# A change to a kernel

A Trainium2 kernel in raw Bass for eight cores. Each change is traced through the code before it is run; then its result is given, and at the end why.

## The inputs

From the reference program:

~~~python
kernel_name = 'mk_prb_d1_jaxref_1024_72dfa4'
~~~

The reference program's inputs, by name, type and shape, before any split over the cores:

~~~text
L0_attn_x: float32 [4, 4096, 1024]
L0_attn_qkv_w: float32 [1024, 3072]
L0_attn_qkv_b: float32 [3072]
L0_attn_rq_w: float32 [1024, 256]
L0_attn_rq_b: float32 [256]
L0_attn_rkv_w: float32 [1024, 512]
L0_attn_rkv_b: float32 [512]
L0_attn_rout_w: float32 [256, 1024]
L0_attn_rout_b: float32 [1024]
L0_attn_out_w: float32 [1024, 1024]
L0_attn_out_b: float32 [1024]
L0_attn_gl_w: float32 [64, 1]
L0_attn_gr_w: float32 [64, 1]
L0_ffn_w_gate: float32 [4096, 1024]
L0_ffn_w_up: float32 [4096, 1024]
L0_ffn_w_down: float32 [1024, 4096]
~~~

## The kernel

This version passes the check below. Parts that the changes do not touch are left out, as marked.

~~~python
import numpy as np
import ml_dtypes
from contextlib import ExitStack
import concourse.bass as bass
import concourse.mybir as mybir
from concourse.bass_utils import run_bass_kernel_spmd
from concourse.alu_op_type import AluOpType as Alu
F32 = mybir.dt.float32
BF16 = mybir.dt.bfloat16
F16 = mybir.dt.float16
I16 = mybir.dt.int16
FP8 = mybir.dt.float8e4
AFT = mybir.ActivationFunctionType
AX = mybir.AxisListType
D = 1024
S = 4096
B = 4
NH = 16
HD = 64
WIN = 128
LD = 256
LH = 4
NLAT = 64
INNER = 4096
T = 2048
NT = 16
NEG = -1.0e9
C_H = 12609024.0
H_OFF = 1536.0
EPS = 1e-5
ARENA0 = 23552
ARENA_CAP = 229376
NXB = 9
def build_nc():
    nc = bass.Bass("TRN2", target_bir_lowering=False)
    def din(name, shape, dt=F32):
        return nc.dram_tensor(name, list(shape), dt, kind="ExternalInput").ap()
# ... lines 38 to 53 left out
    outb_in = din("outb_in", [128, D])
    glgr_in = din("glgr_in", [128, 2, HD])
    identb_in = din("identb_in", [128, 128], BF16)
    identh_in = din("identh_in", [128, 128], F16)
# ... lines 58 to 61 left out
    y = nc.dram_tensor("y", [T, D], F32, kind="ExternalOutput").ap()
    xq_scr = nc.dram_tensor("xq_scr", [NT, 128, D], BF16, kind="Internal").ap()
    attn_scr = nc.dram_tensor("attn_scr", [NT, 128, D], F32, kind="Internal").ap()
    def nbytes(shape, dt):
        size = 1 if dt == FP8 else 2 if dt in (BF16, F16) else 4
        return int(np.prod(shape[1:])) * size
    def AT(name, shape, dt, off):
        assert off % 32 == 0, (name, off)
        assert off + nbytes(shape, dt) <= ARENA_CAP - ARENA0, name
        t = nc.alloc_sbuf_tensor_at(name, list(shape), dt, offset=ARENA0 + off)
        return t.ap()
    cursor = [0]
    def NEXT(name, shape, dt):
        off = cursor[0]
        cursor[0] = (off + nbytes(shape, dt) + 31) // 32 * 32
        return AT(name, shape, dt, off)
    identb = NEXT("identb", [128, 128], BF16)
    identh = NEXT("identh", [128, 128], F16)
    sxr = NEXT("sxr", [128, NT], F32)
    gsc = NEXT("gsc", [128, NT], F32)
    usc = NEXT("usc", [128, NT], F32)
    wsc = NEXT("wsc", [128, 8], F32)
    absS = NEXT("absS", [128, 96], F32)
    stt = NEXT("stt", [128, 4], F32)
    wrow = NEXT("wrow", [128, 4], F32)
    onesf = NEXT("onesf", [128, 130], F32)
    am = NEXT("am", [128, 1], F32)
    t1 = NEXT("t1", [128, 1], F32)
    t3 = NEXT("t3", [128, 1], F32)
    hmax = NEXT("hmax", [128, 128], F32)
    sh_t = NEXT("sh_t", [128, 4], F32)
    dsc_t = NEXT("dsc_t", [128, 4], F32)
    F0 = cursor[0]
    lmask_t = NEXT("lmask_t", [128, 3, 128], BF16)
    latmask_t = NEXT("latmask_t", [128, 16, 64], BF16)
    bins = NEXT("bins", [128, 2], F32)
    qkb = NEXT("qkb", [128, 16], F32)
    rqb = NEXT("rqb", [128, 2], F32)
    rkvb = NEXT("rkvb", [128, 4], F32)
    vb = NEXT("vb", [128, D], F32)
    routb = NEXT("routb", [128, D], F32)
    glgr = NEXT("glgr", [128, 2, HD], F32)
    bvg = NEXT("bvg", [128, NH], F32)
    rbg = NEXT("rbg", [128, NH], F32)
    XN = NEXT("XN", [128, 17, 8, 128], BF16)
    Wqkv = NEXT("Wqkv", [128, 8, 3 * D], BF16)
    Wrq = NEXT("Wrq", [128, 8, LD], BF16)
    Wvg = NEXT("Wvg", [128, 8, NH], BF16)
    Wout = NEXT("Wout", [128, 8, D], BF16)
    RVO = NEXT("RVO", [128, 2, D], BF16)
    RVOg = NEXT("RVOg", [128, 2, NH], BF16)
    ROLL0 = cursor[0]
    q_fm = NEXT("q_fm", [128, 2, 8, 128], BF16)
    rq_fm = NEXT("rq_fm", [128, 2, 128], BF16)
    rkz = NEXT("rkz", [128, 2, 2, 64], BF16)
    k_fm = NEXT("k_fm", [128, 3, 8, 128], BF16)
    vext = NEXT("vext", [128, 3, NH, 66], BF16)
    P = NEXT("P", [128, 2, 4, 256], BF16)
    PT = NEXT("PT", [128, 2, 8, 128], BF16)
    lsf = NEXT("lsf", [128, 4, 64], F32)
    lpb = NEXT("lpb", [128, 256], BF16)
    lpT = NEXT("lpT", [128, 2, 128], BF16)
    slabA = NEXT("slabA", [128, 4, 1024], F32)
    ROLL1 = cursor[0]
    AVs = NEXT("AVs", [128, NH, 66], F32)
    rem = NEXT("rem", [128, D], F32)
    m1 = NEXT("m1", [128, D], BF16)
    m2 = NEXT("m2", [128, D], BF16)
    mixT = NEXT("mixT", [128, 8, 128], BF16)
    OB0 = cursor[0]
    obuf = NEXT("obuf", [128, 2, D], F32)
    XR0 = cursor[0]
    xres = NEXT("xres", [128, 2, D], F32)
    smax = NEXT("smax", [128, 2, 4], F32)
    lm = NEXT("lm", [128, 4], F32)
    lr = NEXT("lr", [128, 4], F32)
    rs = NEXT("rs", [128, NH], F32)
    zt = NEXT("zt", [128, NH], F32)
    et = NEXT("et", [128, NH], F32)
    ga = NEXT("ga", [128, NH], F32)
    gb = NEXT("gb", [128, NH], F32)
    rgl = NEXT("rgl", [128, NH], F32)
    bst = NEXT("bst", [128, 5, 2, 6], F32)
    mvv = NEXT("mvv", [128, 2, 5, 2], F32)
    ve = NEXT("ve", [128, 2, 5], F32)
    sd = NEXT("sd", [128, 2, 5], F32)
    r0 = NEXT("r0", [128, 5], F32)
    tt = NEXT("tt", [128, 5], F32)
    rr = NEXT("rr", [128, 2, 5], F32)
    nm = NEXT("nm", [128, 2, 5], F32)
    amx = NEXT("amx", [128, 5], F32)
    amn = NEXT("amn", [128, 5], F32)
    sq = NEXT("sq", [128, 2, 5], F32)
    xb = AT("xb", [128, NXB, D], F32, ROLL0)
    xnb = AT("xnb", [128, 3, D], BF16, ROLL0 + 4096 * NXB)
    assert ROLL0 + 4096 * NXB + 6144 <= ROLL1
    xqt = AT("xqt", [128, 4, D], BF16, XR0)
    wtmp = AT("wtmp", [128, NH, HD], F32, ROLL1)
    rkvw = AT("rkvw", [128, 8, 2 * LD], BF16, OB0)
    CX0 = OB0 - 3 * 2048 - 4096
    Wrout = AT("Wrout", [128, 2, D], BF16, CX0)
    pooled = AT("pooled", [128, D], BF16, CX0 + 4096)
    pooledT = AT("pooledT", [128, 8, 64], BF16, CX0 + 6144)
    rvz = AT("rvz", [128, 2, 2, 64], BF16, CX0 + 8192)
    poolz = AT("poolz", [128, 196], BF16, CX0 + 8192 + 512)
    WG = AT("WG", [128, 8, INNER], FP8, F0)
    WU = AT("WU", [128, 8, INNER], FP8, F0 + 32768)
    WD = AT("WD", [128, 32, D], FP8, F0 + 65536)
    H = AT("H", [128, 3, INNER], F32, F0 + 98304)
    XQ = AT("XQ", [128, 4, 8, 128], BF16, F0 + 147456)
    slab = AT("slab", [128, 4, 2048], F32, F0 + 155648)
    xh = AT("xh", [128, 2, 32, 128], BF16, F0 + 155648)
    atl = AT("atl", [128, 2, D], F32, F0 + 172032)
    yb = AT("yb", [128, 2, D], F32, F0 + 180224)
    sg_sb = AT("sg_sb", [128, 2, 512], F32, F0 + 188416)
    outb = AT("outb", [128, D], F32, F0 + 192512)
    psum = nc.alloc_psum_tensor("psum", [128, 4096], F32).ap()
    pb = [psum[:, 512 * i:512 * i + 512] for i in range(8)]
    pd = psum[:, 2048:3072]
    es = ExitStack()
    def sem(name):
        return es.enter_context(nc.semaphore(name))
    def sem2(name):
        return [sem(name + "0"), sem(name + "1")]
    pe_done = sem("pe_done")
    act_done = sem("act_done")
    dve_done = sem("dve_done")
    pool_done = sem("pool_done")
    def stage_start(e, n):
        e.wait_ge(pe_done, n)
        e.wait_ge(act_done, n)
        e.wait_ge(dve_done, n)
        e.wait_ge(pool_done, n)
    def stage_end(e, own):
        e.drain().then_inc(own, 1)
# ... lines 197 to 216 left out
    wq_in = sem("wq_in")
    gd_step = sem("gd_step")
    GROUPS = [list(range(0, 5))] + [list(range(a, a + 4))
                                    for a in range(5, 33, 4)]
    NG = len(GROUPS)
    def x_src(j):
        if j == 0:
            return x_halo[:, :]
        if j <= NT:
            return x_own[128 * (j - 1):128 * j, :]
        return x_other[128 * (j - 17):128 * (j - 16), :]
    def is_own(j):
        return 1 <= j <= NT
    def sp_ln(e):
        e.dma_start(out=identb[:, :], in_=identb_in[:, :]).then_inc(ident_in, 16)
        e.dma_start(out=identh[:, :], in_=identh_in[:, :]).then_inc(ident_in, 16)
        e.dma_start(out=poolz[:, :], in_=poolz_in[:, :]).then_inc(ident_in, 16)
        for j in range(33):
# ... lines 235 to 246 left out
            if j == 8:
                for dst, src in [
                    (lmask_t[:, :, :], lmask[:, :, :]),
                    (latmask_t[:, :, :], latmask[:, :, :]),
# ... lines 251 to 254 left out
                ]:
                    e.dma_start(out=dst, in_=src).then_inc(const_in, 16)
    def dve_ln(e):
        n = 0
# ... lines 259 to 261 left out
        for g, js in enumerate(GROUPS):
# ... lines 263 to 278 left out
            e.tensor_scalar(out=ve[:, b, 0:m], in0=mvv[:, b, 0:m, 1],
                            scalar1=EPS, scalar2=None,
                            op0=Alu.add).then_inc(ve_ready, 1)
            for k in own:
                e.tensor_scalar(out=xb[:, js[k] % NXB, :],
# ... lines 284 to 298 left out
            e.tensor_scalar(out=tt[:, 0:m], in0=tt[:, 0:m], scalar1=-0.5,
                            scalar2=1.5, op0=Alu.mult,
                            op1=Alu.add).then_inc(ln_step, 1)
            n += 1
            e.wait_ge(ln_step, n)
# ... lines 304 to 312 left out
            if own:
                lo, hi = own[0], own[-1] + 1
                t0 = js[lo] - 1
                for k in range(lo, hi):
                    e.wait_ge(z_ready, js[k])
                    inst = e.reduce_max(amx[:, k:k + 1],
                                        xb[:, js[k] % NXB, :], axis=AX.X,
                                        apply_absolute_value=True)
                inst.then_inc(ln_step, 1)
                n += 1
# ... lines 323 to 345 left out
        def x_copy(j):
            e.wait_ge(xt_mm, j + 1)
            e.copy(XN[:, j, :, :].rearrange("p a n -> p (a n)"),
                   pb[j % 4].bitcast(BF16)).then_inc(x_evac, 1)
        def xq_copy(i):
            e.wait_ge(xqt_mm, i + 1)
            if i >= 4:
                e.wait_ge(xq_out[i % 4], 16 * (i // 4))
            e.activation(out=xqt[:, i % 4, :], in_=pb[6 + i % 2].bitcast(F16),
                         func=AFT.Copy, bias=-H_OFF).then_inc(xq_evac, 1)
# ... lines 356 to 391 left out
    def pe_ln(e):
        e.wait_ge(ident_in, 48)
        for g, js in enumerate(GROUPS):
            for j in js:
                e.wait_ge(xn_ready, j + 1)
                if j <= NT:
# ... lines 398 to 400 left out
                    for c in range(8):
                        sl = slice(128 * c, 128 * c + 128)
                        inst = e.transpose(bank[:, sl], xnb[:, j % 3, sl],
                                           identb[:, :])
                    inst.then_inc(xt_mm, 1)
                if j == 0:
# ... lines 407 to 428 left out
    def pool_ln(e):
# ... lines 430 to 445 left out
        for r in range(10):
            if r < 8:
                row, dst = Wqkv[:, r, 2048:3072], Wvg[:, r, :]
            else:
                row, dst = (vb, routb)[r - 8][:, :], (bvg, rbg)[r - 8][:, :]
            if n:
                e.wait_ge(gd_step, n)
            e.tensor_tensor(
                out=wtmp[:, :, :],
                in0=row.rearrange("p (h d) -> p h d", h=NH),
                in1=glgr[:, 1 if r == 9 else 0, :].unsqueeze(1).broadcast_to(
                    [128, NH, HD]), op=Alu.mult).then_inc(gd_step, 1)
            n += 1
            for w in (32, 16, 8, 4, 2, 1):
                e.wait_ge(gd_step, n)
                out = wtmp[:, :, 0:w] if w > 1 else dst.unsqueeze(2)
                e.tensor_tensor(out=out, in0=wtmp[:, :, 0:w],
                                in1=wtmp[:, :, w:2 * w],
                                op=Alu.add).then_inc(gd_step, 1)
                n += 1
        e.wait_ge(wq_in, 16 * 6)
# ... lines 467 to 508 left out
    e_gate = sem("e_gate")
    m1_done = sem("m1_done")
    m2_done = sem("m2_done")
    mt_mm = sem("mt_mm")
    mt_evac = sem("mt_evac")
    o_mm = sem("o_mm")
    o_evac = sem("o_evac")
    o_out = sem2("o_out")
    def s_view(p):
        return psum[:, 1024 * p:1024 * p + 1024].rearrange(
            "p (b h j) -> p h b j", b=2, h=4)
# ... lines 520 to 535 left out
    def pe_attn(e):
        def qk_chunk(bank, col, half, j):
            for oc in range(4):
                c0 = col + 512 * half + 128 * oc
                for kk in range(8):
                    inst = e.matmul(bank[:, 128 * oc:128 * oc + 128],
                                    Wqkv[:, kk, c0:c0 + 128], XN[:, j, kk, :],
                                    start=(kk == 0), stop=(kk == 7))
            return inst
        def v_chunk(bank, half, j):
            c0 = 2048 + 512 * half
            for kk in range(8):
                inst = e.matmul(bank[:, :], XN[:, j, kk, :],
                                Wqkv[:, kk, c0:c0 + 512],
                                start=(kk == 0), stop=(kk == 7))
            return inst
        def vgate_chunk(bank, j):
            for kk in range(8):
                inst = e.matmul(bank[:, 256:272], XN[:, j, kk, :],
                                Wvg[:, kk, :], start=(kk == 0),
                                stop=(kk == 7))
            return inst
        def rq_chunk(bank, j):
            for oc in range(2):
                for kk in range(8):
                    inst = e.matmul(bank[:, 128 * oc:128 * oc + 128],
                                    Wrq[:, kk, 128 * oc:128 * oc + 128],
                                    XN[:, j, kk, :], start=(kk == 0),
                                    stop=(kk == 7))
            return inst
        def scores(t, hh):
            for p in range(2):
                e.matmul(pb[2 * p][:, :], identb[:, :],
                         lmask_t[:, 0, :].unsqueeze(1).broadcast_to(
                             [128, 4, 128]), start=True, stop=False)
                e.matmul(pb[2 * p + 1][:, :], identb[:, :],
                         lmask_t[:, 2 if t == 0 else 1, :].unsqueeze(
                             1).broadcast_to([128, 4, 128]),
                         start=True, stop=False)
            for i in range(4):
                oc = 4 * hh + i
                sl = slice(128 * i, 128 * i + 128)
                for kc in range(2):
                    for p in range(2):
                        rows = slice(64 * p, 64 * p + 64)
                        inst = e.matmul(pb[2 * p + kc][:, sl],
                                        q_fm[rows, t % 2, oc, :],
                                        k_fm[rows, (t + 1 - kc) % 3, oc, :],
                                        start=False, stop=(i == 3))
            inst.then_inc(s_mm, 1)
        def p_turn(t, g):
            bank = pb[4].bitcast(BF16)
            for i in range(4):
                for kc in range(2):
                    o = 128 * (2 * i + kc)
                    inst = e.transpose(bank[:, o:o + 128],
                                       P[:, g % 2, i, 128 * kc:128 * kc + 128],
                                       identb[:, :])
            inst.then_inc(t_mm, 1)
        def values(t, g):
            for i in range(4):
                h = 8 * (g // 2) + 2 * i + g % 2
                for kc in range(2):
                    inst = e.matmul(pb[5][:, 66 * i:66 * i + 66],
                                    PT[:, g % 2, 2 * i + kc, :],
                                    vext[:, (t + 1 - kc) % 3, h, :],
                                    start=(kc == 0), stop=(kc == 1))
            inst.then_inc(a_mm, 1)
        def remote(half):
            for pair in range(2):
                inst = e.matmul(pb[6 + half][:, :], lpT[:, pair, :],
                                RVO[:, pair, 512 * half:512 * half + 512],
                                start=(pair == 0), stop=(pair == 1))
            inst.then_inc(r_mm, 1)
# ... lines 610 to 614 left out
        for c in range(8):
            inst = e.transpose(bank[:, 64 * c:64 * c + 64],
                               pooled[0:64, 128 * c:128 * c + 128],
                               identb[0:64, 0:64])
        inst.then_inc(pl_tr, 1)
        e.wait_ge(k_evac, 1)
# ... lines 621 to 633 left out
        e.wait_ge(v_evac, 2)
        qk_chunk(pb[7], 1024, 0, 1).then_inc(k_mm, 1)
        e.wait_ge(rq_evac, 1)
        qk_chunk(pb[6], 1024, 1, 1).then_inc(k_mm, 1)
        e.wait_ge(rkz_ready, 1)
        for pair in range(2):
            for half in range(2):
                inst = e.matmul(pb[2 * pair + half][:, :], rvz[:, pair, :, :],
                                Wrout[:, pair, 512 * half:512 * half + 512],
                                start=True, stop=True)
        inst.then_inc(rvo_mm, 1)
        e.wait_ge(k_evac, 3)
        qk_chunk(pb[7], 0, 0, 1).then_inc(q_mm, 1)
        e.wait_ge(k_evac, 4)
        qk_chunk(pb[6], 0, 1, 1).then_inc(q_mm, 1)
        e.wait_ge(q_evac, 1)
        v_chunk(pb[7], 0, 1).then_inc(v_mm, 1)
        e.wait_ge(q_evac, 2)
        v_chunk(pb[6], 1, 1).then_inc(v_mm, 1)
        e.wait_ge(v_evac, 3)
        rq_chunk(pb[7], 1)
        vgate_chunk(pb[7], 1).then_inc(rq_mm, 1)
        for t in range(NT + 1):
            now = t < NT
            nxt = t + 1 < NT
            prev = t >= 1
            if now:
                e.wait_ge(q_evac, 2 * t + 2)
                e.wait_ge(k_evac, 2 * t + 4)
                if prev:
                    e.wait_ge(ex_done, 4 * t)
                else:
                    e.wait_ge(rvo_ready, 1)
                scores(t, 0)
                e.wait_ge(rq_evac, t + 2)
                e.wait_ge(v_evac, 2 * t + 4)
                e.wait_ge(r_evac, 2 * t)
                e.matmul(pb[6][:, 0:256], identb[:, :],
                         latmask_t[:, t, :].unsqueeze(1).broadcast_to(
                             [128, 4, 64]), start=True, stop=False)
                for oc in range(2):
                    inst = e.matmul(pb[6][:, 128 * oc:128 * oc + 128],
                                    rq_fm[:, oc, :], rkz[:, oc, :, :],
                                    start=False, stop=(oc == 1))
                inst.then_inc(ls_mm, 1)
            if nxt:
                qk_chunk(pb[7], 1024, 0, t + 2).then_inc(k_mm, 1)
                e.wait_ge(lsub, t + 1)
                qk_chunk(pb[6], 1024, 1, t + 2).then_inc(k_mm, 1)
            if now:
                e.wait_ge(ex_done, 4 * t + 1)
                e.wait_ge(pt_evac, 4 * t)
                p_turn(t, 0)
            if nxt:
                e.wait_ge(k_evac, 2 * t + 5)
                qk_chunk(pb[7], 0, 0, t + 2).then_inc(q_mm, 1)
            if now:
                e.wait_ge(ex_done, 4 * t + 2)
                e.wait_ge(pt_evac, 4 * t + 1)
                p_turn(t, 1)
                e.wait_ge(a_evac, 4 * t)
                values(t, 0)
                scores(t, 1)
            if prev:
                e.wait_ge(m1_done, t)
                e.wait_ge(m2_done, t)
                for half in range(2):
                    if half == 0 and nxt:
                        e.wait_ge(k_evac, 2 * t + 6)
                    elif half == 0 and now:
                        e.wait_ge(lsub, t + 1)
                    elif half == 0:
                        e.wait_ge(r_evac, 2 * t)
                    elif nxt:
                        e.wait_ge(q_evac, 2 * t + 3)
                    else:
                        e.wait_ge(rq_evac, t + 2)
                    for c in range(4):
                        f = slice(512 * half + 128 * c,
                                  512 * half + 128 * c + 128)
                        dst = pb[6 + half][:, 128 * c:128 * c + 128]
                        e.matmul(dst, m1[:, f], identb[:, :],
                                 start=True, stop=False)
                        inst = e.matmul(dst, m2[:, f], identb[:, :],
                                        start=False, stop=True)
                    inst.then_inc(mt_mm, 1)
            if now:
                e.wait_ge(pt_evac, 4 * t + 2)
                e.wait_ge(a_evac, 4 * t + 1)
                values(t, 1)
                e.wait_ge(lnorm, t + 1)
                bank = pb[4].bitcast(BF16)
                e.transpose(bank[:, 0:128], lpb[:, 0:128], identb[:, :])
                e.transpose(bank[:, 128:256], lpb[:, 128:256],
                            identb[:, :]).then_inc(lt_mm, 1)
            if nxt:
                if prev:
                    e.wait_ge(mt_evac, 2 * t - 1)
                else:
                    e.wait_ge(k_evac, 2 * t + 6)
                qk_chunk(pb[6], 0, 1, t + 2).then_inc(q_mm, 1)
            if prev:
                e.wait_ge(mt_evac, 2 * t)
                for half in range(2):
                    if half == 1 and nxt:
                        e.wait_ge(q_evac, 2 * t + 4)
                    for kk in range(8):
                        inst = e.matmul(pb[7 - half][:, :], mixT[:, kk, :],
                                        Wout[:, kk,
                                             512 * half:512 * half + 512],
                                        start=(kk == 0), stop=(kk == 7))
                    inst.then_inc(o_mm, 1)
            if now:
                e.wait_ge(ex_done, 4 * t + 3)
                e.wait_ge(lt_evac, t + 1)
                p_turn(t, 2)
            if nxt:
                if prev:
                    e.wait_ge(o_evac, 2 * t - 1)
                else:
                    e.wait_ge(q_evac, 2 * t + 3)
                v_chunk(pb[7], 0, t + 2).then_inc(v_mm, 1)
            if now:
                if prev:
                    e.wait_ge(o_evac, 2 * t)
                else:
                    e.wait_ge(q_evac, 2 * t + 4)
                remote(0)
                e.wait_ge(ex_done, 4 * t + 4)
                e.wait_ge(pt_evac, 4 * t + 3)
                p_turn(t, 3)
                e.wait_ge(a_evac, 4 * t + 2)
                values(t, 2)
                if nxt:
                    e.wait_ge(v_evac, 2 * t + 5)
                else:
                    e.wait_ge(o_evac, 2 * t - 1)
                remote(1)
            if nxt:
                e.wait_ge(r_evac, 2 * t + 1)
                v_chunk(pb[6], 1, t + 2).then_inc(v_mm, 1)
            if now:
                e.wait_ge(pt_evac, 4 * t + 4)
                e.wait_ge(a_evac, 4 * t + 3)
                values(t, 3)
                e.wait_ge(r_evac, 2 * t + 2)
                if nxt:
                    rq_chunk(pb[7], t + 2)
                    vgate_chunk(pb[7], t + 2)
                for pair in range(2):
# ... lines 784 to 788 left out
        e.matmul(pb[4][0:1, 0:3], onesf[:, 0:1], stt[:, 0:3],
                 start=True, stop=True).then_inc(abs_tot, 1)
        e.wait_ge(abs_row, 1)
        e.matmul(pb[5][:, 0:3], onesf[0:1, 1:129], wrow[0:1, 0:3],
                 start=True, stop=True).then_inc(abs_tot, 1)
    def dve_attn(e):
        def k_copy(bank, half, j):
            e.wait_ge(k_mm, 2 * j + half + 1)
            e.tensor_tensor(
                out=k_fm[:, j % 3, 4 * half:4 * half + 4, :],
                in0=bank.rearrange("p (a n) -> p a n", a=4),
                in1=qkb[:, 8 + 4 * half:12 + 4 * half].unsqueeze(
                    2).broadcast_to([128, 4, 128]),
                op=Alu.add).then_inc(k_evac, 1)
        def q_copy(bank, half, t):
            e.wait_ge(q_mm, 2 * t + half + 1)
            e.scalar_tensor_tensor(
                out=q_fm[:, t % 2, 4 * half:4 * half + 4, :],
                in0=bank.rearrange("p (a n) -> p a n", a=4), scalar=0.125,
                in1=qkb[:, 4 * half:4 * half + 4].unsqueeze(
                    2).broadcast_to([128, 4, 128]),
                op0=Alu.mult, op1=Alu.add).then_inc(q_evac, 1)
        def v_copy(bank, half, j):
            e.wait_ge(v_mm, 2 * j + half + 1)
            sl = slice(512 * half, 512 * half + 512)
            e.tensor_tensor(
                out=vext[:, j % 3, 8 * half:8 * half + 8, 0:64],
                in0=bank.rearrange("p (h d) -> p h d", h=8),
                in1=vb[:, sl].rearrange("p (h d) -> p h d", h=8),
                op=Alu.add).then_inc(v_evac, 1)
        def rq_copy(bank, n, j, q, g):
            e.wait_ge(rq_mm, n + 1)
            last = None
            if j is not None:
                last = e.tensor_tensor(out=vext[:, j % 3, :, 65],
                                       in0=bank[:, 256:272], in1=bvg[:, :],
                                       op=Alu.add)
            if g:
                last = e.tensor_tensor(out=rgl[:, :], in0=bank[:, 272:288],
                                       in1=rbg[:, :], op=Alu.add)
            if q:
                last = e.scalar_tensor_tensor(
                    out=rq_fm[:, :, :],
                    in0=bank[:, 0:256].rearrange("p (a n) -> p a n", a=2),
                    scalar=0.125, in1=rqb[:, :].unsqueeze(2).broadcast_to(
                        [128, 2, 128]), op0=Alu.mult, op1=Alu.add)
            last.then_inc(rq_evac, 1)
        def row_max(t, g):
            e.wait_ge(s_mm, 2 * t + g // 2 + 1)
            e.tensor_reduce(out=smax[:, g % 2, :], in_=s_view(g % 2),
                            axis=AX.XY, op=Alu.max,
                            negate=True).then_inc(mx_done, 1)
        def pt_copy(t, g):
            e.wait_ge(t_mm, 4 * t + g + 1)
            if 4 * t + g >= 2:
                e.wait_ge(a_mm, 4 * t + g - 1)
            e.tensor_copy(PT[:, g % 2, :, :].rearrange("p a n -> p (a n)"),
                          pb[4].bitcast(BF16)).then_inc(pt_evac, 1)
# ... lines 847 to 850 left out
        for half in range(2):
# ... lines 852 to 865 left out
        for oc in range(2):
            for p in range(2):
                rows = slice(64 * p, 64 * p + 64)
                e.tensor_scalar(out=rkz[rows, oc, p, :],
                                in0=pb[5][rows, 64 * oc:64 * oc + 64],
                                scalar1=rkvb[rows, oc:oc + 1], scalar2=None,
                                op0=Alu.add)
                inst = e.tensor_scalar(
                    out=rvz[rows, oc, p, :],
                    in0=pb[5][rows, 128 + 64 * oc:192 + 64 * oc],
                    scalar1=rkvb[rows, 2 + oc:3 + oc], scalar2=None,
                    op0=Alu.add)
        inst.then_inc(rkz_ready, 1)
        rq_copy(pb[6], 0, 0, False, False)
        k_copy(pb[7], 0, 1)
        k_copy(pb[6], 1, 1)
# ... lines 882 to 884 left out
        v_copy(pb[6], 1, 1)
        rq_copy(pb[7], 1, 1, True, False)
        e.wait_ge(rvo_ready, 1)
        for pair in range(2):
            if pair:
                e.wait_ge(rvo_step, 3)
            e.tensor_tensor(
                out=obuf[:, 0, :].rearrange("p (h d) -> p h d", h=NH),
                in0=RVO[:, pair, :].rearrange("p (h d) -> p h d", h=NH),
                in1=glgr[:, 1, :].unsqueeze(1).broadcast_to([128, NH, HD]),
                op=Alu.mult).then_inc(rvo_step, 1)
            e.wait_ge(rvo_step, 3 * pair + 1)
            e.tensor_reduce(
                out=zt[:, :],
                in_=obuf[:, 0, :].rearrange("p (h d) -> p h d", h=NH),
                axis=AX.X, op=Alu.add).then_inc(rvo_step, 1)
            e.wait_ge(rvo_step, 3 * pair + 2)
            e.tensor_copy(RVOg[:, pair, :], zt[:, :]).then_inc(rvo_step, 1)
        def o_copy(half, k):
            e.wait_ge(o_mm, 2 * k + half + 1)
            sl = slice(512 * half, 512 * half + 512)
            e.tensor_tensor(out=obuf[:, k % 2, sl], in0=pb[7 - half][:, :],
                            in1=xres[:, k % 2, sl],
                            op=Alu.add).then_inc(o_evac, 1)
        def r_copy(half, t):
            e.wait_ge(r_mm, 2 * t + half + 1)
            sl = slice(512 * half, 512 * half + 512)
            e.tensor_tensor(out=rem[:, sl], in0=pb[6 + half][:, :],
                            in1=routb[:, sl], op=Alu.add).then_inc(r_evac, 1)
        gs = 0
        for t in range(NT + 1):
            now = t < NT
            nxt = t + 1 < NT
            prev = t >= 1
            if prev:
                e.wait_ge(a_evac, 4 * t)
                e.reciprocal(out=rs[:, :],
                             in_=AVs[:, :, 64]).then_inc(gstep, 1)
                gs += 1
                e.wait_ge(gstep, gs)
                if t == 1:
                    e.tensor_scalar(out=rs[:, :], in0=rs[:, :],
                                    scalar1=bins[:, 0:1], scalar2=None,
                                    op0=Alu.mult).then_inc(gstep, 1)
                    gs += 1
                    e.wait_ge(gstep, gs)
                e.tensor_tensor(out=zt[:, :], in0=AVs[:, :, 65], in1=rs[:, :],
                                op=Alu.mult).then_inc(gstep, 1)
                gs += 1
                e.wait_ge(gstep, gs)
                e.tensor_tensor(out=zt[:, :], in0=zt[:, :], in1=rgl[:, :],
                                op=Alu.add).then_inc(z_gate, 1)
            if now:
                row_max(t, 0)
            if prev:
                e.wait_ge(e_gate, t)
                e.tensor_scalar(out=et[:, :], in0=et[:, :], scalar1=1.0,
                                scalar2=None, op0=Alu.add).then_inc(gstep, 1)
                gs += 1
                e.wait_ge(gstep, gs)
                e.reciprocal(out=zt[:, :], in_=et[:, :]).then_inc(gstep, 1)
                gs += 1
                e.wait_ge(gstep, gs)
                e.tensor_scalar(out=gb[:, :], in0=zt[:, :], scalar1=-1.0,
                                scalar2=1.0, op0=Alu.mult, op1=Alu.add)
                e.tensor_tensor(out=ga[:, :], in0=zt[:, :], in1=rs[:, :],
                                op=Alu.mult).then_inc(gstep, 1)
                gs += 1
            if now:
                e.wait_ge(ls_mm, t + 1)
                lsc = pb[6][:, 0:256].rearrange("p (h l) -> p h l", h=4)
                e.tensor_reduce(out=lm[:, :], in_=lsc, axis=AX.X,
                                op=Alu.max).then_inc(lmx_done, 1)
                e.wait_ge(lmx_done, t + 1)
                e.tensor_tensor(out=lsf[:, :, :], in0=lsc,
                                in1=lm[:, :].unsqueeze(2).broadcast_to(
                                    [128, 4, 64]),
                                op=Alu.subtract).then_inc(lsub, 1)
                row_max(t, 1)
            if nxt:
                k_copy(pb[7], 0, t + 2)
            if prev:
                e.wait_ge(gstep, gs)
                if t >= 2:
                    e.wait_ge(mt_mm, 2 * (t - 1))
                e.tensor_tensor(
                    out=m1[:, :].rearrange("p (h d) -> p h d", h=NH),
                    in0=AVs[:, :, 0:64], in1=ga[:, :].unsqueeze(
                        2).broadcast_to([128, NH, HD]),
                    op=Alu.mult).then_inc(m1_done, 1)
            if now:
                pt_copy(t, 0)
            if prev:
                e.tensor_tensor(
                    out=m2[:, :].rearrange("p (h d) -> p h d", h=NH),
                    in0=rem[:, :].rearrange("p (h d) -> p h d", h=NH),
                    in1=gb[:, :].unsqueeze(2).broadcast_to([128, NH, HD]),
                    op=Alu.mult).then_inc(m2_done, 1)
            if nxt:
                k_copy(pb[6], 1, t + 2)
                q_copy(pb[7], 0, t + 1)
            if now:
                pt_copy(t, 1)
                e.wait_ge(lexp, t + 1)
                e.reduce_sum(lr[:, :], lsf[:, :, :],
                             axis=AX.X).then_inc(lstep, 1)
                e.wait_ge(lstep, 2 * t + 1)
                e.reciprocal(out=lm[:, :], in_=lr[:, :]).then_inc(lstep, 1)
                e.wait_ge(lstep, 2 * t + 2)
                if t == 0:
                    e.tensor_scalar(out=lm[:, :], in0=lm[:, :],
                                    scalar1=bins[:, 1:2], scalar2=None,
                                    op0=Alu.mult).then_inc(gstep, 1)
                    gs += 1
                    e.wait_ge(gstep, gs)
                else:
                    e.wait_ge(lt_mm, t)
                e.tensor_tensor(
                    out=lpb[:, :].rearrange("p (h l) -> p h l", h=4),
                    in0=lsf[:, :, :], in1=lm[:, :].unsqueeze(2).broadcast_to(
                        [128, 4, 64]), op=Alu.mult).then_inc(lnorm, 1)
                row_max(t, 2)
                row_max(t, 3)
                e.wait_ge(lt_mm, t + 1)
                if prev:
                    e.wait_ge(rq_mm, t + 2)
                e.tensor_copy(lpT[:, :, :].rearrange("p a n -> p (a n)"),
                              pb[4].bitcast(BF16)[:, 0:256]
                              ).then_inc(lt_evac, 1)
            if nxt:
                q_copy(pb[6], 1, t + 1)
            if prev:
                k = t - 1
                e.wait_ge(xr_in[k % 2], 16 * (k // 2 + 1))
                if k >= 2:
                    e.wait_ge(o_out[k % 2], 16 * (k // 2))
                o_copy(0, k)
                o_copy(1, k)
            if now:
                pt_copy(t, 2)
            if nxt:
                v_copy(pb[7], 0, t + 2)
            if now:
                r_copy(0, t)
                pt_copy(t, 3)
                r_copy(1, t)
            if nxt:
                v_copy(pb[6], 1, t + 2)
            if now:
                rq_copy(pb[7], t + 2, t + 2 if nxt else None, nxt, True)
        e.wait_ge(abs_done, 96)
        e.reduce_sum(stt[:, 0:1], absS[:, 0:32], axis=AX.X)
        e.reduce_sum(stt[:, 1:2], absS[:, 32:64], axis=AX.X)
        e.reduce_sum(stt[:, 2:3], absS[:, 64:96],
                     axis=AX.X).then_inc(abs_sum, 1)
        e.wait_ge(abs_tot, 1)
        e.tensor_copy(wrow[0:1, 0:3], pb[4][0:1, 0:3]).then_inc(abs_row, 1)
        e.wait_ge(abs_tot, 2)
        e.tensor_scalar(out=wsc[:, 3:6], in0=pb[5][:, 0:3],
                        scalar1=1.0 / (D * INNER), scalar2=1e-5,
                        op0=Alu.mult, op1=Alu.max).then_inc(gstep, 1)
        gs += 1
        e.wait_ge(gstep, gs)
        e.reciprocal(out=wsc[:, 0:3], in_=wsc[:, 3:6])
        e.tensor_scalar(out=gsc[:, :], in0=sxr[:, :], scalar1=wsc[:, 3:4],
                        scalar2=None, op0=Alu.mult)
        e.tensor_scalar(out=usc[:, :], in0=sxr[:, :], scalar1=wsc[:, 4:5],
                        scalar2=None, op0=Alu.mult)
    def act_attn(e):
        def slab_sum(idx):
            e.wait_ge(ab_in[idx % 4], 16 * (idx // 4 + 1))
            e.activation(out=slabA[:, idx % 4, :], in_=slabA[:, idx % 4, :],
                         func=AFT.Abs,
                         accum_out=absS[:, idx:idx + 1]).then_inc(abs_done, 1)
        def exps(t, g):
            n = 4 * t + g
            e.wait_ge(mx_done, n + 1)
            if n >= 2:
                e.wait_ge(t_mm, n - 1)
            for i in range(4):
                inst = e.activation(
                    out=P[:, g % 2, i, :].rearrange("p (b j) -> p b j", b=2),
                    in_=s_view(g % 2)[:, i, :, :], func=AFT.Exp,
                    bias=smax[:, g % 2, i:i + 1], scale=1.0)
            inst.then_inc(ex_done, 1)
        def values_copy(t, g):
            e.wait_ge(a_mm, 4 * t + g + 1)
            if g == 0 and t >= 1:
                e.wait_ge(m1_done, t)
            h0 = 8 * (g // 2) + g % 2
            e.copy(AVs[:, h0:h0 + 7:2, :],
                   pb[5][:, 0:264].rearrange("p (i c) -> p i c", i=4)
                   ).then_inc(a_evac, 1)
        e.wait_ge(rvo_mm, 1)
        for b in range(4):
            inst = e.copy(RVO[:, b // 2, 512 * (b % 2):512 * (b % 2) + 512],
                          pb[b][:, :])
        inst.then_inc(rvo_ready, 1)
        for t in range(NT + 1):
            now = t < NT
            prev = t >= 1
            if prev:
                e.wait_ge(z_gate, t)
                e.activation(out=et[:, :], in_=zt[:, :], func=AFT.Exp,
                             scale=-1.0).then_inc(e_gate, 1)
            if now:
                exps(t, 0)
                e.wait_ge(lsub, t + 1)
                e.activation(out=lsf[:, :, :], in_=lsf[:, :, :],
                             func=AFT.Exp).then_inc(lexp, 1)
                exps(t, 1)
                slab_sum(6 * t)
                values_copy(t, 0)
            if prev:
                for half in range(2):
                    e.wait_ge(mt_mm, 2 * t - 1 + half)
                    if half == 0 and t >= 2:
                        e.wait_ge(o_mm, 2 * (t - 1))
                    e.copy(mixT[:, 4 * half:4 * half + 4, :].rearrange(
                        "p a n -> p (a n)"),
                        pb[6 + half][:, :]).then_inc(mt_evac, 1)
            if now:
                values_copy(t, 1)
                exps(t, 2)
                exps(t, 3)
                slab_sum(6 * t + 1)
                slab_sum(6 * t + 2)
                slab_sum(6 * t + 3)
                values_copy(t, 2)
                slab_sum(6 * t + 4)
                values_copy(t, 3)
                slab_sum(6 * t + 5)
    def pool_attn(e):
        for s in range(3):
            e.memset(vext[:, s, :, 64:65], 1.0)
        e.memset(rkz[:, :, :, :], 0.0)
        e.memset(rvz[:, :, :, :], 0.0).then_inc(init_ready, 1)
        for k in range(NT):
            e.wait_ge(o_evac, 2 * k + 2)
            e.dma_start(out=attn_scr[k, :, :],
                        in_=obuf[:, k % 2, :]).then_inc(o_out[k % 2], 16)
        e.wait_ge(o_out[0], 16 * 8)
        e.wait_ge(o_out[1], 16 * 8)
    GRP = 3
    slab_in = [sem("slab_in%d" % i) for i in range(4)]
    slab_round = sem("slab_round")
    slab_clip = sem("slab_clip")
    xqf_in = [sem("xqf_in%d" % i) for i in range(4)]
    ht_mm = sem("ht_mm")
    ht_evac = sem("ht_evac")
    g_mm = sem("g_mm")
    u_mm = sem("u_mm")
    silu_ready = sem("silu_ready")
    h_ready = sem("h_ready")
    hmax_ready = sem("hmax_ready")
    hs_step = sem("hs_step")
    hs_ready = sem("hs_ready")
    hround = sem("hround")
    d_mm = sem("d_mm")
    fin_in = sem2("fin_in")
    fin_done = sem("fin_done")
    fin_bias = sem("fin_bias")
    outb_ready = sem("outb_ready")
    y_out = sem2("y_out")
    def gu_no(t, nt):
        return GRP * nt + t if t < GRP else 8 * t + nt
    def ht_no(t, g):
        return 4 * t + g
    def slab_ints(idx):
        return slab[:, idx % 4, :].bitcast(I16).rearrange(
            "p (n two) -> p n two", two=2)[:, :, 0]
    def sp_ffn(e):
        e.dma_start(out=outb[:, :], in_=outb_in[:, :]).then_inc(outb_ready, 16)
        for t in range(4):
            e.dma_start(out=XQ[:, t, :, :].rearrange("p a n -> p (a n)"),
                        in_=xq_scr[t, :, :]).then_inc(xqf_in[t], 16)
        for idx in range(48):
            mat, sl = divmod(idx, 32)
            if mat == 0:
                nt, piece = divmod(sl, 4)
                src = (wg_l, wu_l)[piece // 2][2 * nt + piece % 2, :, :]
            else:
                src = wd_l[sl, :, :]
            if idx >= 4:
                e.wait_ge(slab_clip, idx - 3)
            e.dma_start(out=slab[:, idx % 4, :],
# ... lines 1171 to 1184 left out
        def round_slab(idx):
            mat = 2 if idx >= 32 else (idx % 4) // 2
            e.wait_ge(slab_in[idx % 4], 16 * (idx // 4 + 1))
            e.activation(out=slab_ints(idx), in_=slab[:, idx % 4, :],
                         func=AFT.Copy,
                         scale=wsc[:, mat:mat + 1]).then_inc(slab_round, 1)
        def silu(t, nt):
            i = gu_no(t, nt)
            e.wait_ge(g_mm, i + 1)
            if i >= 2:
                e.wait_ge(h_ready, i - 1)
            e.activation(out=sg_sb[:, i % 2, :], in_=pb[i % 2][:, :],
                         func=AFT.Silu,
                         scale=gsc[:, t:t + 1]).then_inc(silu_ready, 1)
        def round_h(t):
            e.wait_ge(hs_ready, t + 1)
            for g in range(4):
                hp = H[:, t % 3, 1024 * g:1024 * g + 1024]
                e.activation(out=hp, in_=hp, func=AFT.Copy,
                             scale=sh_t[:, t % 4:t % 4 + 1],
                             bias=C_H).then_inc(hround, 1)
# ... lines 1206 to 1222 left out
    def dve_ffn(e):
        def clip_slab(idx):
            e.wait_ge(slab_round, idx + 1)
            ints = slab_ints(idx)
            if idx < 32:
                nt, piece = divmod(idx, 4)
                k0 = 4 * (piece % 2)
                dst = (WG, WU)[piece // 2][:, k0:k0 + 4,
                                           512 * nt:512 * nt + 512]
                ints = ints.rearrange("p (a n) -> p a n", a=4)
            else:
                dst = WD[:, 2 * (idx - 32):2 * (idx - 32) + 2, :]
                ints = ints.rearrange("p (a n) -> p a n", a=2)
            e.tensor_scalar(out=dst, in0=ints, scalar1=1.0, scalar2=-1.0,
                            op0=Alu.min, op1=Alu.max,
                            saturate=False).then_inc(slab_clip, 1)
        def evac_h(t, g):
            n = ht_no(t, g)
            e.wait_ge(ht_mm, n + 1)
            if g == 0 and t >= 2:
                e.wait_ge(d_mm, t - 1)
            e.tensor_scalar(
                out=xh[:, t % 2, 8 * g:8 * g + 8, :].rearrange(
                    "p a n -> p (a n)"),
                in0=pb[6 + n % 2].bitcast(F16), scalar1=H_OFF, scalar2=None,
                op0=Alu.subtract).then_inc(ht_evac, 1)
        def gated(t, nt):
            i = gu_no(t, nt)
            hp = H[:, t % 3, 512 * nt:512 * nt + 512]
            e.wait_ge(silu_ready, i + 1)
            e.wait_ge(u_mm, i + 1)
            e.scalar_tensor_tensor(
                out=hp, in0=pb[2 + i % 2][:, :], scalar=usc[:, t:t + 1],
                in1=sg_sb[:, i % 2, :], op0=Alu.mult,
                op1=Alu.mult).then_inc(h_ready, 1)
            e.wait_ge(h_ready, i + 1)
            e.reduce_max(hmax[:, 8 * t + nt:8 * t + nt + 1], hp, axis=AX.X,
                         apply_absolute_value=True).then_inc(hmax_ready, 1)
        def scales(t):
            e.wait_ge(hmax_ready, gu_no(t, 7) + 1)
# ... lines 1263 to 1276 left out
        def final(k):
            e.wait_ge(d_mm, k + 1)
            e.wait_ge(fin_bias, k + 1)
            if k >= 2:
                e.wait_ge(y_out[k % 2], 16 * (k // 2))
            e.scalar_tensor_tensor(
                out=yb[:, k % 2, :], in0=pd[:, :],
                scalar=dsc_t[:, k % 4:k % 4 + 1], in1=atl[:, k % 2, :],
                op0=Alu.mult, op1=Alu.add).then_inc(fin_done, 1)
        for idx in range(4):
            clip_slab(idx)
# ... lines 1288 to 1339 left out
        def down(k):
            e.wait_ge(ht_evac, ht_no(k, 3) + 1)
            if k >= 1:
                e.wait_ge(fin_done, k)
            for kc in range(32):
                e.matmul(pd[:, 0:512], xh[:, k % 2, kc, :], WD[:, kc, 0:512],
                         start=(kc == 0), stop=(kc == 31))
                inst = e.matmul(pd[:, 512:1024], xh[:, k % 2, kc, :],
                                WD[:, kc, 512:1024],
                                start=(kc == 0), stop=(kc == 31))
            inst.then_inc(d_mm, 1)
# ... lines 1351 to 1371 left out
    def pool_ffn(e):
        e.wait_ge(outb_ready, 16)
        for k in range(NT):
            e.wait_ge(fin_in[k % 2], 16 * (k // 2 + 1))
            e.tensor_tensor(out=atl[:, k % 2, :], in0=atl[:, k % 2, :],
                            in1=outb[:, :], op=Alu.add).then_inc(fin_bias, 1)
            e.wait_ge(fin_done, k + 1)
            e.dma_start(out=y[128 * k:128 * k + 128, :],
                        in_=yb[:, k % 2, :]).then_inc(y_out[k % 2], 16)
        e.wait_ge(y_out[0], 16 * 8)
        e.wait_ge(y_out[1], 16 * 8)
    def sync_program(e):
        sp_ln(e)
        stage_start(e, 1)
        sp_attn(e)
        stage_start(e, 2)
        sp_ffn(e)
    def vector_program(e):
        dve_ln(e)
        stage_end(e, dve_done)
        stage_start(e, 1)
        dve_attn(e)
        stage_end(e, dve_done)
        stage_start(e, 2)
        dve_ffn(e)
    def scalar_program(e):
        act_ln(e)
        stage_end(e, act_done)
        stage_start(e, 1)
        act_attn(e)
        stage_end(e, act_done)
        stage_start(e, 2)
        act_ffn(e)
    def tensor_program(e):
        pe_ln(e)
        stage_end(e, pe_done)
        stage_start(e, 1)
        pe_attn(e)
        stage_end(e, pe_done)
        stage_start(e, 2)
        pe_ffn(e)
    def gpsimd_program(e):
        pool_ln(e)
        stage_end(e, pool_done)
        stage_start(e, 1)
        pool_attn(e)
        stage_end(e, pool_done)
        stage_start(e, 2)
        pool_ffn(e)
# ... lines 1421 to 1432 left out
    before = np.where(c >= r, 0.0, NEG)
# ... lines 1434 to 1450 left out
def _build_inputs(inputs):
# ... lines 1452 to 1468 left out
    def gate_up_slabs(m):
        t = m.T.reshape(2, 4, 128, 8, 512).transpose(3, 0, 2, 1, 4)
        return np.ascontiguousarray(t).reshape(16, 128, 2048)
# ... lines 1472 to 1476 left out
    def rows(b):
        return np.ascontiguousarray(np.broadcast_to(b, (128, b.size)))
    def columns(b):
        return np.ascontiguousarray(b.reshape(-1, 128).T)
    glgr = np.ascontiguousarray(np.broadcast_to(
        np.stack([gl_w[:, 0], gr_w[:, 0]]), (128, 2, 64)))
    identb = np.eye(128, dtype=f).astype(ml_dtypes.bfloat16)
    identh = np.eye(128, dtype=np.float16)
    poolz = np.zeros((128, 196), f)
# ... lines 1486 to 1488 left out
    shared = dict(qkv_w=qkv_w, rq_w=rq_w, rkv_w=rkv_w, rout_w=rout_w,
# ... lines 1490 to 1492 left out
                  routb_in=rows(rout_b), outb_in=rows(out_b),
                  glgr_in=glgr, identb_in=identb, identh_in=identh,
                  poolz_in=poolz)
    in_maps = []
    for core in range(8):
# ... lines 1498 to 1513 left out
def kernel(**inputs):
    in_maps = _build_inputs(inputs)
    if _nc_cache[0] is None:
        _nc_cache[0] = build_nc()
    nc = _nc_cache[0]
    res = run_bass_kernel_spmd(nc, in_maps, core_ids=list(range(8)))
    out = np.empty((B, S, D), np.float32)
    for core in range(8):
        b, h = core // 2, core % 2
        out[b, 2048 * h:2048 * h + 2048] = res.results[core]["y"]
    return out
~~~

## The check

Each version is built for the chip and then run in the instruction-level simulator with its race detector on. The run must end, and the outputs must be finite and agree with the reference within bounds. A version can fail by a data race, a semaphore race, a deadlock, NaN or inf, wrong values, a read of memory that it has not written, or a refusal by the build. The simulator fills memory that was never written with NaN and refuses most reads of bytes that still belong to an earlier tile. The race detector takes semaphore waits and drains, with what follows from them, as order. Queue order serves between TensorE's matmuls and transposes, except in the row-tile case below; on another engine it does not order a compute instruction's write after an earlier compute instruction's read, whatever the distance. It also counts as data races, when nothing orders them, two engines on one PSUM bank and 32-partition quadrant, reads included; two matmuls from different row tiles of one tiling mode into one bank and quadrant; and two Pool instructions in which different Q7 cores both read or both write the same 16 partitions, the cores being counted from each operand's start partition. A wait on an engine's compute instruction covers its earlier compute instructions. Most reads of SBUF or PSUM bytes last written under another tensor's name are refused, padding included.

## Change 1, to the kernel above

~~~diff
--- before.py
+++ after.py
@@ -126,7 +126,6 @@
     AVs = NEXT("AVs", [128, NH, 66], F32)
     rem = NEXT("rem", [128, D], F32)
     m1 = NEXT("m1", [128, D], BF16)
-    m2 = NEXT("m2", [128, D], BF16)
     mixT = NEXT("mixT", [128, 8, 128], BF16)
     OB0 = cursor[0]
     obuf = NEXT("obuf", [128, 2, D], F32)
@@ -696,7 +695,6 @@
                 scores(t, 1)
             if prev:
                 e.wait_ge(m1_done, t)
-                e.wait_ge(m2_done, t)
                 for half in range(2):
                     if half == 0 and nxt:
                         e.wait_ge(k_evac, 2 * t + 6)
@@ -711,11 +709,9 @@
                     for c in range(4):
                         f = slice(512 * half + 128 * c,
                                   512 * half + 128 * c + 128)
-                        dst = pb[6 + half][:, 128 * c:128 * c + 128]
-                        e.matmul(dst, m1[:, f], identb[:, :],
-                                 start=True, stop=False)
-                        inst = e.matmul(dst, m2[:, f], identb[:, :],
-                                        start=False, stop=True)
+                        dst = pb[6 + half].bitcast(BF16)[
+                            :, 128 * c:128 * c + 128]
+                        inst = e.transpose(dst, m1[:, f], identb[:, :])
                     inst.then_inc(mt_mm, 1)
             if now:
                 e.wait_ge(pt_evac, 4 * t + 2)
@@ -965,21 +961,25 @@
                 k_copy(pb[7], 0, t + 2)
             if prev:
                 e.wait_ge(gstep, gs)
+                rem3 = rem[:, :].rearrange("p (h d) -> p h d", h=NH)
+                e.tensor_tensor(
+                    out=rem3, in0=rem3, in1=gb[:, :].unsqueeze(
+                        2).broadcast_to([128, NH, HD]),
+                    op=Alu.mult).then_inc(m2_done, 1)
+            if now:
+                pt_copy(t, 0)
+            if prev:
+                e.tensor_tensor(
+                    out=AVs[:, :, 0:64], in0=AVs[:, :, 0:64],
+                    in1=ga[:, :].unsqueeze(2).broadcast_to([128, NH, HD]),
+                    op=Alu.mult).then_inc(m2_done, 1)
+                e.wait_ge(m2_done, 2 * t)
                 if t >= 2:
                     e.wait_ge(mt_mm, 2 * (t - 1))
                 e.tensor_tensor(
                     out=m1[:, :].rearrange("p (h d) -> p h d", h=NH),
-                    in0=AVs[:, :, 0:64], in1=ga[:, :].unsqueeze(
-                        2).broadcast_to([128, NH, HD]),
-                    op=Alu.mult).then_inc(m1_done, 1)
-            if now:
-                pt_copy(t, 0)
-            if prev:
-                e.tensor_tensor(
-                    out=m2[:, :].rearrange("p (h d) -> p h d", h=NH),
-                    in0=rem[:, :].rearrange("p (h d) -> p h d", h=NH),
-                    in1=gb[:, :].unsqueeze(2).broadcast_to([128, NH, HD]),
-                    op=Alu.mult).then_inc(m2_done, 1)
+                    in0=AVs[:, :, 0:64], in1=rem3,
+                    op=Alu.add).then_inc(m1_done, 1)
             if nxt:
                 k_copy(pb[6], 1, t + 2)
                 q_copy(pb[7], 0, t + 1)
@@ -1102,7 +1102,8 @@
                         e.wait_ge(o_mm, 2 * (t - 1))
                     e.copy(mixT[:, 4 * half:4 * half + 4, :].rearrange(
                         "p a n -> p (a n)"),
-                        pb[6 + half][:, :]).then_inc(mt_evac, 1)
+                        pb[6 + half].bitcast(BF16)[:, 0:512]
+                        ).then_inc(mt_evac, 1)
             if now:
                 values_copy(t, 1)
                 exps(t, 2)
~~~

### Trace

1. Hunks in order.
 a. `m2 = NEXT(...)` goes: 128 x 1024 BF16, 2048 bytes per partition. Every later `NEXT` slides down 2048, and so does `OB0`, from which `CX0` is formed.
 b. `pe_attn`: `e.wait_ge(m2_done, t)` goes.
 c. `pe_attn`: two accumulating identity matmuls become one BF16 transpose of `m1` into `pb[6 + half].bitcast(BF16)`.
 d. `dve_attn`: `rem` and `AVs[:, :, 0:64]` are scaled in place, each incrementing `m2_done`. Then `m1` is their sum, incrementing `m1_done`. The `mt_mm` wait moves after `pt_copy(t, 0)`.
 e. `act_attn`: the `mixT` copy reads `pb[6 + half].bitcast(BF16)[:, 0:512]`.

2. Hunk a, layout, relative to `ROLL1`. `AVs` is 16*66*4 = 4224 bytes, 0..4224. `rem` is 4096, 4224..8320. `m1` is 2048, 8320..10368.
 Before: `m2` 10368..12416, `mixT` 12416..14464, `OB0` = 14464. After: `mixT` 10368..12416, `OB0` = 12416. All sizes are multiples of 32, so no padding enters.

3. The aliases. `CX0 = OB0 - 3 * 2048 - 4096` is unchanged text, so it stays `OB0 - 10240`. Before, 14464 - 10240 = 4224, the exact start of `rem`. After, 12416 - 10240 = 2176, inside `AVs`.
 The constant 3 * 2048 counted `m1`, `m2` and `mixT`, and only two of them remain.
 New places: `Wrout` (2*1024*2 = 4096) 2176..6272, `pooled` 6272..8320, `pooledT` 8320..9344, `rvz` 10368..10880, `poolz` 10880..11272. `rkvw` still begins at `OB0` and fills `obuf`'s 8192 bytes.

4. Who else lives in 2176..4224? `wtmp = AT("wtmp", [128, NH, HD], F32, ROLL1)` is 16*64*4 = 4096 bytes, 0..4096. Before, `Wrout` started at 4224, 128 bytes past its end. After, `wtmp` and `Wrout` share 2176..4096, 1920 bytes in each partition: `Wrout[:, 0, 0:960]`.

5. Are both alive together? `wtmp` is written by the Pool loop in `pool_ln`, `for r in range(10)`. The first `tensor_tensor` of each trip covers `wtmp[:, :, :]`, so all 4096 bytes, ten times. The halving passes then write `wtmp[:, :, 0:w]`.
 `Wrout` is read in `pe_attn` as the moving operand of the `rvo_mm` matmuls, `Wrout[:, pair, 512 * half:512 * half + 512]`. Its load must come earlier, and that line is not printed.

6. Where can the load be? Lines 430 to 445 of `pool_ln` and parts of `sp_ln` and `sp_attn` are left out. Printed evidence: `e.wait_ge(wq_in, 16 * 6)` stands after the loop, so six weight loads are collected there, while the loop needs only the V part of `Wqkv`, `vb`, `routb` and `glgr`. DRAM inputs default to F32 and `Wrout` is BF16; the Trainium skill's DMA page says a cast during DMA is only for a load issued from GpSimd. A cast load would thus sit on Pool, probably issued before the loop and awaited after it.
 In that arrangement the `Wrout` DMA and the `wtmp` writes touch the same 1920 bytes with no wait between them. The DMA runs on its own engines, and in that arrangement no wait on its completion semaphore orders it.

7. The other arrangements. If the load were fully awaited before the loop, the Pool writes would destroy `Wrout[:, 0, 0:960]` and the PE read would meet bytes last written under `wtmp`'s name: a refused read. If it were issued after the last `gd_step` wait, or in `sp_attn` after `stage_start(e, 1)`, the sharing would be harmless. That the old layout put `Wrout` just past `wtmp`, though `AVs` is free at that time, suggests both are live in the first stage.

8. The remaining aliases in the attention stage. `AVs` is first written by `values_copy(0, 0)`, and ACT first passes `e.wait_ge(rvo_mm, 1)`, after the `Wrout` reads. `rem` is first written by `r_copy(0, 0)` after `r_mm`, which follows the PE's reads of `pooled` and `Wrout`. `m1` over `pooledT` is first written at t = 1, and `mixT` over `rvz` and `poolz` later still. These close.

9. Hunks b and d, order. At t = 1, `m2_done` goes to 1 with the `rem` scaling and 2 with the `AVs` scaling, and `e.wait_ge(m2_done, 2 * t)` needs 2. At t = 8: 15, 16, needs 16. At t = 16: 31, 32, needs 32. No other waiter of `m2_done` remains.
 Is `gb` ready? It is issued before the `ga` instruction that increments `gstep`, and a wait on an engine's compute instruction covers its earlier compute instructions; `e.wait_ge(gstep, gs)` precedes both scalings. The same wait covers `r_copy(1, t-1)`, the last writer of `rem`.

10. Can `rem` be overwritten too early? `r_copy(0, t)` waits `r_mm` 2t+1, and PE issues `remote(0)` after `e.wait_ge(m1_done, t)`, which follows the sum's read of `rem`. `values_copy(t, 0)` waits `m1_done` t before rewriting `AVs`. The write to `m1` waits `mt_mm` 2(t-1), all transposes of the previous trip. Each is closed by its own wait.

11. Deadlock from the later `m1`? PE waits `m1_done` t after `p_turn(t, 0)`, `p_turn(t, 1)`, `values(t, 0)` and `scores(t, 1)`. DVE needs only `t_mm` 4t+1 for `pt_copy(t, 0)` before the sum, already met. `p_turn(t, 1)` waits `pt_evac` 4t+1, given by that same `pt_copy`. `values_copy(t, 0)` waits `m1_done` on ACT, and the sum needs nothing from it. No cycle appears.

12. Hunks c and e. A transpose of BF16 `m1` with BF16 `identb` writes BF16 into PSUM, 128 contiguous elements from offsets 0, 256, 512 and 768 bytes, all whole words. The skill's PSUM page says such a transpose clears the bank's bits and overwrites; the bank's other groups at that point are finished, and the next ones begin with `start=True`. Four chunks give 512 elements, and the copy reads exactly 0:512 into `mixT[:, 4*half:4*half+4, :]`. Value: (AVs*ga + rem*gb) transposed, rounded once to BF16, which agrees with the old sum to BF16 accuracy.

13. Weighing. The arithmetic and semaphores of hunks b to e hold. The fault lies in hunk a: `CX0` falls 2048 bytes into `AVs`, and `Wrout` overlaps `wtmp` by 1920 bytes. The load line is unseen, but the `wq_in` wait after the loop makes an unordered DMA write against Pool's `wtmp` accesses the likeliest first failure. A refused read of `Wrout` ranks second, and a pass stays possible only if the load comes after the loop. The forecast is a data race.

Verdict before the run: it fails with a data race (chance of passing: 10 in 100).

### Result

The version failed with a data race.

~~~text
RaceCondition: Single-core race (core 0)
WRITE(wtmp_117) without proper synchronization with prior op WRITE(Wrout_119) that updates wq_in to 64, but this WRITE only waited on wq_in >= 0. The prior op is SDMA packets on SWDGE queue 0 (qPoolDynamic) engines 0,1,2,3,4,5,6,7,8,9,10,11,12,13,14,15 (#4 on engine 0).
Prior Instruction I-15076 :  PL DMACopy out=[dt.bfloat16@Wrout_119_set:[[2048, 128], [1024, 2], [1, 1024]]] in=[dt.float32@rout_w_set:[[1024, 128], [131072, 2], [1, 1024]]] queue=qPoolDynamic mode=Copy oob_is_err=True cce_op=AluOpType.bypass single_packet=False ant_dge_precooked=False  update:S[wq_in]+=16
Current Instruction I-15081 :  PL TensorTensor out=[dt.float32@wtmp_117_set:[[1024, 128], [1, 1024]]] in=[dt.bfloat16@Wqkv_71_set+2048:[[24576, 128], [1, 1024]], dt.float32@glgr_67_set:[[128, 128], [0, 16], [1, 64]]] op=AluOpType.mult  update:S[gd_step]++1
~~~

## Trying a fix

Steps 3, 4 and 6 found this: Pool's `wtmp` write (I-15081) meets the `Wrout` load (I-15076, `wq_in` to 64) unawaited. `CX0` must return to 4224; `rvz` and `poolz` must then move down into the gap after `pooledT`, or they would land on `rkvw` at `OB0`.

~~~diff
--- before.py
+++ after.py
@@ -158,10 +158,10 @@
     wtmp = AT("wtmp", [128, NH, HD], F32, ROLL1)
     rkvw = AT("rkvw", [128, 8, 2 * LD], BF16, OB0)
-    CX0 = OB0 - 3 * 2048 - 4096
+    CX0 = OB0 - 2 * 2048 - 4096
     Wrout = AT("Wrout", [128, 2, D], BF16, CX0)
     pooled = AT("pooled", [128, D], BF16, CX0 + 4096)
     pooledT = AT("pooledT", [128, 8, 64], BF16, CX0 + 6144)
-    rvz = AT("rvz", [128, 2, 2, 64], BF16, CX0 + 8192)
-    poolz = AT("poolz", [128, 196], BF16, CX0 + 8192 + 512)
+    rvz = AT("rvz", [128, 2, 2, 64], BF16, CX0 + 7168)
+    poolz = AT("poolz", [128, 196], BF16, CX0 + 7168 + 512)
     WG = AT("WG", [128, 8, INNER], FP8, F0)
     WU = AT("WU", [128, 8, INNER], FP8, F0 + 32768)
~~~

Relative to `ROLL1`, `wtmp` ends at 4096 and `Wrout` fills 4224..8320, `pooled` 8320..10368, `pooledT` 10368..11392, `rvz` 11392..11904 and `poolz` 11904..12296, below `rkvw` at 12416. The last three now share `mixT`, first written at t = 1, after `rvo_mm`. The new risk is a left-out user of these buffers, or a fault in the in-place scalings or transposes that the race hid; the waits traced for those hold, so a pass is likely. Chance of passing: 88 in 100.

The patched version passed the check.

The run confirms that the new places of `Wrout`, `pooled`, `pooledT`, `rvz` and `poolz` and the change's other hunks pass together; no hunk was tested alone, and the patched version was not run on a chip. The patch cures the fault by disjoint addresses, adds no wait and keeps the whole change. It gives up the 1024 spare bytes after `pooledT`. The offsets stay hand-counted, and no printed place needs the same repair.

## Why change 1 failed

Rule, from the Trainium skill's DMA page: the issue of a DMA does not tell that its data has landed; the full count on its completion semaphore does. Before the change, disjoint addresses protected the pair, not a wait.

A chip could be harmed (not run): `wtmp` writes destroy `Wrout[:, 0, 0:960]` if the load lands first, and the load can spoil the running sums if it lands during them.

The trace in hindsight. Steps 3 and 4 decided it, and both hold. Step 11 is false in "DVE needs only `t_mm` 4t+1 for `pt_copy(t, 0)`": for t >= 1 that copy also waits `a_mm` 4t - 1, and for t >= 2 the sum also waits `mt_mm` 2(t - 1). Both come from the previous trip's PE work, so its finding of no cycle stands.

Step 6 guessed the load's place from left-out lines. The message settles it: Pool issues the load, float32 to bfloat16, before the loop's first write, with no wait on `wq_in`. That closes step 7's harmless placements and its fully awaited one. Step 7's "harmless" after the last `gd_step` wait would also need a wait that covers the final `w = 1` add: the last wait in the printed loop stands before that add, which still reads `wtmp`. Step 5 is false for that same pass: at `w = 1` the result goes to `dst`, not to `wtmp[:, :, 0:w]`. Neither slip changes the verdict.

In the patched version step 8's aliases shift: `Wrout` lies on `rem`, `pooled` on `m1`, and `pooledT`, `rvz` and `poolz` on `mixT`. `rem` is first written after `r_mm`, and `m1` and `mixT` at t = 1, so step 8's reasoning carries over.

To carry over. When a buffer is removed from or resized in a running allocator, recompute every hand-written offset taken back from a later cursor, and check each moved alias against every buffer that may be alive at the same time, here `wtmp` against a `Wrout` load still in flight.
